# Reordering of the loads, stores and layer-norm statistics across blocks in the final MLP phase (sync and vector streams)

A Trainium2 kernel in raw Bass, reviewed for correctness before it was run.

## The reference

~~~python
import numpy as np
import jax
import jax.numpy as jnp
def _softmax(x, axis=-1):
    return jax.nn.softmax(x, axis=axis)
def _gelu(x):
    return jax.nn.gelu(x, approximate=True)
def _silu(x):
    return jax.nn.silu(x)
def _sigmoid(x):
    return jax.nn.sigmoid(x)
def _layernorm(x, axis=-1, eps=1e-05):
    m = jnp.mean(x, axis=axis, keepdims=True)
    v = jnp.var(x, axis=axis, keepdims=True)
    return (x - m) / jnp.sqrt(v + eps)
def _scatter_add(tgt, idx, src, axis=0):
    return tgt.at[idx].add(src)
def _segment_sum(src, seg, n):
    return jax.ops.segment_sum(src, seg, n)
kernel_name = 'mk_xattn_seq_d2_seqx_r8_9627bb'
def setup_inputs(seed: int=0):
    np.random.seed(seed)
    _w = jnp.asarray
    def _rec_inputs():
        import jax
        import jax.numpy as jnp
        _rk = jax.random.key(seed)
        x = -0.0002928 + 1 * jax.random.normal(jax.random.fold_in(_rk, 1), (64, 64, 256), jnp.float32)
        _lenS = 64 - jax.random.randint(jax.random.fold_in(_rk, 7), (64,), 0, max(1, 64 // 4) + 1, jnp.int32)
        _lenS2 = 64 - jax.random.randint(jax.random.fold_in(_rk, 8), (64,), 0, max(1, 64 // 4) + 1, jnp.int32)
        _ctx_2048P = jax.random.normal(jax.random.fold_in(_rk, 11), (64, 16, 256), jnp.float32)
        _ctx_2048c = jax.random.dirichlet(jax.random.fold_in(_rk, 511), 0.3 * jnp.ones((16,), jnp.float32), (64, 64))
        _ctx_2048t = jnp.einsum('bsk,bkd->bsd', _ctx_2048c, _ctx_2048P)
        _ctx_2048t = _ctx_2048t * jax.lax.rsqrt(jnp.mean(jnp.square(_ctx_2048t)) + 1e-12) * 0.953939
        ctx_2048 = -1.39393e-06 + 0.999914 * (_ctx_2048t + 0.3 * jax.random.normal(jax.random.fold_in(_rk, 611), (64, 64, 256), jnp.float32))
        return (x, ctx_2048)
    x, ctx_2048 = _rec_inputs()
    def _L0_xattn_setup():
        import jax, jax.numpy as jnp
        import numpy as np
        EPS = 1e-05
        def _inorm(x):
            m = jnp.mean(x, axis=-1, keepdims=True)
            v = jnp.var(x, axis=-1, keepdims=True)
            return (x - m) * jax.lax.rsqrt(v + EPS)
        def _conv1x1(W, b, x):
            return jnp.einsum('oc,bct->bot', W, x) + b[None, :, None]
        key = jax.random.key(seed)
        ks = jax.random.split(key, 10)
        B, C, T = (4, 64, 256)
        s = 1.0 / np.sqrt(C)
        return {'x_c': jax.random.normal(ks[0], (B, C, T), jnp.float32), 'x_s': jax.random.normal(ks[1], (B, C, T), jnp.float32), 'Wn': jax.random.normal(ks[2], (C, C), jnp.float32) * s, 'bn': jax.random.normal(ks[3], (C,), jnp.float32) * s, 'Wm': jax.random.normal(ks[4], (C, C), jnp.float32) * s, 'bm': jax.random.normal(ks[5], (C,), jnp.float32) * s, 'Wl': jax.random.normal(ks[6], (C, C), jnp.float32) * s, 'bl': jax.random.normal(ks[7], (C,), jnp.float32) * s, 'Wo': jax.random.normal(ks[8], (C, C), jnp.float32) * s, 'bo': jax.random.normal(ks[9], (C,), jnp.float32) * s}
    _L0_xattn_all = _L0_xattn_setup()
    _L0_xattn_in = {k: v for k, v in _L0_xattn_all.items() if k in ('Wn', 'bn', 'Wm', 'bm', 'Wl', 'bl', 'Wo', 'bo')}
    del _L0_xattn_all
    def _L1_xattn_setup():
        import jax, jax.numpy as jnp
        import numpy as np
        B, Q, S1, S2 = (4, 32, 256, 256)
        D, H, K, F = (256, 16, 128, 1024)
        LN_EPS = 1e-05
        def _layer_norm(x, scale, offset):
            mu = jnp.mean(x, axis=-1, keepdims=True)
            var = jnp.var(x, axis=-1, keepdims=True)
            return (x - mu) * jax.lax.rsqrt(var + LN_EPS) * scale + offset
        def _cross_attention(q_in, kv_in, wq, bq, wk, bk, wv, bv, wo, bo, bias_k, bias_v):
            b, q_len, _ = q_in.shape
            t = kv_in.shape[1]
            qh = (q_in @ wq + bq).reshape(b, q_len, H, K)
            kh = (kv_in @ wk + bk).reshape(b, t, H, K)
            vh = (kv_in @ wv + bv).reshape(b, t, H, K)
            kh = jnp.concatenate([kh, jnp.broadcast_to(bias_k, (b, 1, H, K))], axis=1)
            vh = jnp.concatenate([vh, jnp.broadcast_to(bias_v, (b, 1, H, K))], axis=1)
            scale = jnp.sqrt(jnp.asarray(K, q_in.dtype))
            logits = jnp.einsum('bqhk,bthk->bhqt', qh, kh) / scale
            weights = jax.nn.softmax(logits, axis=-1)
            ctx = jnp.einsum('bhqt,bthk->bqhk', weights, vh).reshape(b, q_len, H * K)
            return ctx @ wo + bo
        def _forward(x, xf_1, xf_2, ln1_scale, ln1_offset, wq1, bq1, wk1, bk1, wv1, bv1, wo1, bo1, bias_k1, bias_v1, ln2_scale, ln2_offset, wq2, bq2, wk2, bk2, wv2, bv2, wo2, bo2, bias_k2, bias_v2, ln_mlp_scale, ln_mlp_offset, w_fc1, b_fc1, w_fc2, b_fc2):
            res = x
            h = _layer_norm(x, ln1_scale, ln1_offset)
            x = res + _cross_attention(h, xf_1, wq1, bq1, wk1, bk1, wv1, bv1, wo1, bo1, bias_k1, bias_v1)
            res = x
            h = _layer_norm(x, ln2_scale, ln2_offset)
            x = res + _cross_attention(h, xf_2, wq2, bq2, wk2, bk2, wv2, bv2, wo2, bo2, bias_k2, bias_v2)
            h = _layer_norm(x, ln_mlp_scale, ln_mlp_offset)
            h = jax.nn.gelu(h @ w_fc1 + b_fc1, approximate=False) @ w_fc2 + b_fc2
            return x + h
        key = jax.random.key(seed)
        ks = iter(jax.random.split(key, 64))
        def rn(shape, s=0.02):
            return jax.random.normal(next(ks), shape, jnp.float32) * s
        inp = {'x': rn((B, Q, D), 1.0), 'xf_1': rn((B, S1, D), 1.0), 'xf_2': rn((B, S2, D), 1.0)}
        for i in (1, 2):
            inp[f'ln{i}_scale'] = jnp.ones((D,), jnp.float32)
            inp[f'ln{i}_offset'] = jnp.zeros((D,), jnp.float32)
            inp[f'wq{i}'] = rn((D, H * K))
            inp[f'bq{i}'] = jnp.zeros((H * K,), jnp.float32)
            inp[f'wk{i}'] = rn((D, H * K))
            inp[f'bk{i}'] = jnp.zeros((H * K,), jnp.float32)
            inp[f'wv{i}'] = rn((D, H * K))
            inp[f'bv{i}'] = jnp.zeros((H * K,), jnp.float32)
            inp[f'wo{i}'] = rn((H * K, D))
            inp[f'bo{i}'] = jnp.zeros((D,), jnp.float32)
            inp[f'bias_k{i}'] = rn((1, 1, H, K))
            inp[f'bias_v{i}'] = rn((1, 1, H, K))
        inp['ln_mlp_scale'] = jnp.ones((D,), jnp.float32)
        inp['ln_mlp_offset'] = jnp.zeros((D,), jnp.float32)
        inp['w_fc1'] = rn((D, F))
        inp['b_fc1'] = jnp.zeros((F,), jnp.float32)
        inp['w_fc2'] = rn((F, D))
        inp['b_fc2'] = jnp.zeros((D,), jnp.float32)
        return inp
    _L1_xattn_all = _L1_xattn_setup()
    _L1_xattn_in = {k: v for k, v in _L1_xattn_all.items() if k in ('ln1_scale', 'ln1_offset', 'wq1', 'bq1', 'wk1', 'bk1', 'wv1', 'bv1', 'wo1', 'bo1', 'bias_k1', 'bias_v1', 'ln2_scale', 'ln2_offset', 'wq2', 'bq2', 'wk2', 'bk2', 'wv2', 'bv2', 'wo2', 'bo2', 'bias_k2', 'bias_v2', 'ln_mlp_scale', 'ln_mlp_offset', 'w_fc1', 'b_fc1', 'w_fc2', 'b_fc2')}
    del _L1_xattn_all
    return {'x': x, 'ctx_2048': ctx_2048, 'L0_xattn_Wn': _L0_xattn_in['Wn'], 'L0_xattn_bn': _L0_xattn_in['bn'], 'L0_xattn_Wm': _L0_xattn_in['Wm'], 'L0_xattn_bm': _L0_xattn_in['bm'], 'L0_xattn_Wl': _L0_xattn_in['Wl'], 'L0_xattn_bl': _L0_xattn_in['bl'], 'L0_xattn_Wo': _L0_xattn_in['Wo'], 'L0_xattn_bo': _L0_xattn_in['bo'], 'L1_xattn_ln1_scale': _L1_xattn_in['ln1_scale'], 'L1_xattn_ln1_offset': _L1_xattn_in['ln1_offset'], 'L1_xattn_wq1': _L1_xattn_in['wq1'], 'L1_xattn_bq1': _L1_xattn_in['bq1'], 'L1_xattn_wk1': _L1_xattn_in['wk1'], 'L1_xattn_bk1': _L1_xattn_in['bk1'], 'L1_xattn_wv1': _L1_xattn_in['wv1'], 'L1_xattn_bv1': _L1_xattn_in['bv1'], 'L1_xattn_wo1': _L1_xattn_in['wo1'], 'L1_xattn_bo1': _L1_xattn_in['bo1'], 'L1_xattn_bias_k1': _L1_xattn_in['bias_k1'], 'L1_xattn_bias_v1': _L1_xattn_in['bias_v1'], 'L1_xattn_ln2_scale': _L1_xattn_in['ln2_scale'], 'L1_xattn_ln2_offset': _L1_xattn_in['ln2_offset'], 'L1_xattn_wq2': _L1_xattn_in['wq2'], 'L1_xattn_bq2': _L1_xattn_in['bq2'], 'L1_xattn_wk2': _L1_xattn_in['wk2'], 'L1_xattn_bk2': _L1_xattn_in['bk2'], 'L1_xattn_wv2': _L1_xattn_in['wv2'], 'L1_xattn_bv2': _L1_xattn_in['bv2'], 'L1_xattn_wo2': _L1_xattn_in['wo2'], 'L1_xattn_bo2': _L1_xattn_in['bo2'], 'L1_xattn_bias_k2': _L1_xattn_in['bias_k2'], 'L1_xattn_bias_v2': _L1_xattn_in['bias_v2'], 'L1_xattn_ln_mlp_scale': _L1_xattn_in['ln_mlp_scale'], 'L1_xattn_ln_mlp_offset': _L1_xattn_in['ln_mlp_offset'], 'L1_xattn_w_fc1': _L1_xattn_in['w_fc1'], 'L1_xattn_b_fc1': _L1_xattn_in['b_fc1'], 'L1_xattn_w_fc2': _L1_xattn_in['w_fc2'], 'L1_xattn_b_fc2': _L1_xattn_in['b_fc2']}
def reference(x, ctx_2048, L0_xattn_Wn, L0_xattn_bn, L0_xattn_Wm, L0_xattn_bm, L0_xattn_Wl, L0_xattn_bl, L0_xattn_Wo, L0_xattn_bo, L1_xattn_ln1_scale, L1_xattn_ln1_offset, L1_xattn_wq1, L1_xattn_bq1, L1_xattn_wk1, L1_xattn_bk1, L1_xattn_wv1, L1_xattn_bv1, L1_xattn_wo1, L1_xattn_bo1, L1_xattn_bias_k1, L1_xattn_bias_v1, L1_xattn_ln2_scale, L1_xattn_ln2_offset, L1_xattn_wq2, L1_xattn_bq2, L1_xattn_wk2, L1_xattn_bk2, L1_xattn_wv2, L1_xattn_bv2, L1_xattn_wo2, L1_xattn_bo2, L1_xattn_bias_k2, L1_xattn_bias_v2, L1_xattn_ln_mlp_scale, L1_xattn_ln_mlp_offset, L1_xattn_w_fc1, L1_xattn_b_fc1, L1_xattn_w_fc2, L1_xattn_b_fc2):
    import jax
    import jax.numpy as jnp
    def _L0_xattn_ref(x_c, x_s, Wn, bn, Wm, bm, Wl, bl, Wo, bo):
        import jax, jax.numpy as jnp
        import numpy as np
        EPS = 1e-05
        def _inorm(x):
            m = jnp.mean(x, axis=-1, keepdims=True)
            v = jnp.var(x, axis=-1, keepdims=True)
            return (x - m) * jax.lax.rsqrt(v + EPS)
        def _conv1x1(W, b, x):
            return jnp.einsum('oc,bct->bot', W, x) + b[None, :, None]
        Mn = _conv1x1(Wn, bn, _inorm(x_c))
        Mm = _conv1x1(Wm, bm, _inorm(x_s))
        A = jax.nn.softmax(jnp.einsum('bct,bcs->bts', Mn, Mm), axis=-1)
        Ml = _conv1x1(Wl, bl, x_s)
        Mo = jnp.einsum('bcs,bts->bct', Ml, A)
        return _conv1x1(Wo, bo, Mo) + x_c
    def _L1_xattn_ref(x, xf_1, xf_2, ln1_scale, ln1_offset, wq1, bq1, wk1, bk1, wv1, bv1, wo1, bo1, bias_k1, bias_v1, ln2_scale, ln2_offset, wq2, bq2, wk2, bk2, wv2, bv2, wo2, bo2, bias_k2, bias_v2, ln_mlp_scale, ln_mlp_offset, w_fc1, b_fc1, w_fc2, b_fc2):
        import jax, jax.numpy as jnp
        import numpy as np
        B, Q, S1, S2 = (4, 32, 256, 256)
        D, H, K, F = (256, 16, 128, 1024)
        LN_EPS = 1e-05
        def _layer_norm(x, scale, offset):
            mu = jnp.mean(x, axis=-1, keepdims=True)
            var = jnp.var(x, axis=-1, keepdims=True)
            return (x - mu) * jax.lax.rsqrt(var + LN_EPS) * scale + offset
        def _cross_attention(q_in, kv_in, wq, bq, wk, bk, wv, bv, wo, bo, bias_k, bias_v):
            b, q_len, _ = q_in.shape
            t = kv_in.shape[1]
            qh = (q_in @ wq + bq).reshape(b, q_len, H, K)
            kh = (kv_in @ wk + bk).reshape(b, t, H, K)
            vh = (kv_in @ wv + bv).reshape(b, t, H, K)
            kh = jnp.concatenate([kh, jnp.broadcast_to(bias_k, (b, 1, H, K))], axis=1)
            vh = jnp.concatenate([vh, jnp.broadcast_to(bias_v, (b, 1, H, K))], axis=1)
            scale = jnp.sqrt(jnp.asarray(K, q_in.dtype))
            logits = jnp.einsum('bqhk,bthk->bhqt', qh, kh) / scale
            weights = jax.nn.softmax(logits, axis=-1)
            ctx = jnp.einsum('bhqt,bthk->bqhk', weights, vh).reshape(b, q_len, H * K)
            return ctx @ wo + bo
        def _forward(x, xf_1, xf_2, ln1_scale, ln1_offset, wq1, bq1, wk1, bk1, wv1, bv1, wo1, bo1, bias_k1, bias_v1, ln2_scale, ln2_offset, wq2, bq2, wk2, bk2, wv2, bv2, wo2, bo2, bias_k2, bias_v2, ln_mlp_scale, ln_mlp_offset, w_fc1, b_fc1, w_fc2, b_fc2):
            res = x
            h = _layer_norm(x, ln1_scale, ln1_offset)
            x = res + _cross_attention(h, xf_1, wq1, bq1, wk1, bk1, wv1, bv1, wo1, bo1, bias_k1, bias_v1)
            res = x
            h = _layer_norm(x, ln2_scale, ln2_offset)
            x = res + _cross_attention(h, xf_2, wq2, bq2, wk2, bk2, wv2, bv2, wo2, bo2, bias_k2, bias_v2)
            h = _layer_norm(x, ln_mlp_scale, ln_mlp_offset)
            h = jax.nn.gelu(h @ w_fc1 + b_fc1, approximate=False) @ w_fc2 + b_fc2
            return x + h
        return _forward(x, xf_1, xf_2, ln1_scale, ln1_offset, wq1, bq1, wk1, bk1, wv1, bv1, wo1, bo1, bias_k1, bias_v1, ln2_scale, ln2_offset, wq2, bq2, wk2, bk2, wv2, bv2, wo2, bo2, bias_k2, bias_v2, ln_mlp_scale, ln_mlp_offset, w_fc1, b_fc1, w_fc2, b_fc2)
    x = _L0_xattn_ref(x, ctx_2048, L0_xattn_Wn, L0_xattn_bn, L0_xattn_Wm, L0_xattn_bm, L0_xattn_Wl, L0_xattn_bl, L0_xattn_Wo, L0_xattn_bo)
    x = _L1_xattn_ref(x, ctx_2048, ctx_2048, L1_xattn_ln1_scale, L1_xattn_ln1_offset, L1_xattn_wq1, L1_xattn_bq1, L1_xattn_wk1, L1_xattn_bk1, L1_xattn_wv1, L1_xattn_bv1, L1_xattn_wo1, L1_xattn_bo1, L1_xattn_bias_k1, L1_xattn_bias_v1, L1_xattn_ln2_scale, L1_xattn_ln2_offset, L1_xattn_wq2, L1_xattn_bq2, L1_xattn_wk2, L1_xattn_bk2, L1_xattn_wv2, L1_xattn_bv2, L1_xattn_wo2, L1_xattn_bo2, L1_xattn_bias_k2, L1_xattn_bias_v2, L1_xattn_ln_mlp_scale, L1_xattn_ln_mlp_offset, L1_xattn_w_fc1, L1_xattn_b_fc1, L1_xattn_w_fc2, L1_xattn_b_fc2)
    return x
_drawn_inputs = setup_inputs
def setup_inputs(seed=0):
    import zlib
    import numpy as np
    out = dict(_drawn_inputs(seed))
    spreads = {'L1_xattn_ln1_scale': (1.0, 0.6),
     'L1_xattn_ln1_offset': (0.0, 0.8),
     'L1_xattn_bq1': (0.0, 0.8),
     'L1_xattn_bk1': (0.0, 2.0),
     'L1_xattn_bv1': (0.0, 0.1),
     'L1_xattn_bo1': (0.0, 0.1),
     'L1_xattn_ln2_scale': (1.0, 0.6),
     'L1_xattn_ln2_offset': (0.0, 0.8),
     'L1_xattn_bq2': (0.0, 0.8),
     'L1_xattn_bk2': (0.0, 2.0),
     'L1_xattn_bv2': (0.0, 0.1),
     'L1_xattn_bo2': (0.0, 0.1),
     'L1_xattn_ln_mlp_scale': (1.0, 0.6),
     'L1_xattn_ln_mlp_offset': (0.0, 0.8),
     'L1_xattn_b_fc1': (0.0, 0.349),
     'L1_xattn_b_fc2': (0.0, 0.1)}
    factors = {'L0_xattn_bm': 64.0,
     'L1_xattn_wq1': 8.0,
     'L1_xattn_wk1': 8.0,
     'L1_xattn_bias_k1': 64.0,
     'L1_xattn_bias_v1': 64.0,
     'L1_xattn_wq2': 8.0,
     'L1_xattn_wk2': 8.0,
     'L1_xattn_bias_k2': 64.0,
     'L1_xattn_bias_v2': 64.0}
    for name, (base, spread) in spreads.items():
        noise = np.random.default_rng([zlib.crc32(name.encode()), seed]).standard_normal(out[name].shape)
        drawn = base * np.exp(spread * noise) if base else spread * noise
        out[name] = jnp.asarray(drawn.astype(out[name].dtype))
    for name, factor in factors.items():
        out[name] = (out[name] * factor).astype(out[name].dtype)
    return out
~~~

## The kernel before

This version passed the check below.

Parts that the change does not touch are left out, as marked.

~~~python
import concourse.bass as bass
from concourse import mybir
F32 = mybir.dt.float32
F32R = mybir.dt.float32r
ACT = mybir.ActivationFunctionType
ALU = mybir.AluOpType
AX = mybir.AxisListType
P = 128
BATCH, Q, D = 64, 64, 256
H, K, F = 16, 128, 1024
LAYERS = 2
TOK = 512
BLOCKS = BATCH * Q // TOK
PAIRS = TOK // P
DC = D // P
HG = 4
GROUPS = H // HG
SLOTS = GROUPS * PAIRS
KEYS = Q + 1
FT = F // P
EPS = 1e-5
SCALE = float(K) ** -0.5
ZPAIRS = BATCH // 2
ZUN = 4
def projections(slot, last):
    if slot < 12:
        uses = ([("Q", slot + 4, 0)], [("K", slot + 4, 0)], [("V", slot + 3, 0)])
# ... lines 28 to 33 left out
    else:
        uses = ([("Q", 3, 1)], [("K", 3, 1)], [("V", 2, 1)])
    return [[u for u in part if not (last and u[2])] for part in uses]
PROLOGUE = [("X", 0, 0), ("X", 1, 0), ("X", 2, 0), ("X", 3, 0), ("Q", 0, 0), ("K", 0, 0), ("Q", 1, 0), ("V", 0, 0),
            ("K", 1, 0), ("Q", 2, 0), ("K", 2, 0), ("V", 1, 0), ("Q", 3, 0), ("K", 3, 0), ("V", 2, 0)]
def bank_plan(uses, first_bank, before):
# ... lines 40 to 44 left out
    return plan
def block_plan(last):
    uses = [u for s in range(SLOTS) for part in projections(s, last) for u in part]
    return bank_plan(uses, len(PROLOGUE) % 2, [("K", 3, 0), ("V", 2, 0)])
def ge(engine, sem, value):
    if isinstance(value, int) and value <= 0:
        return
    engine.wait_ge(sem, value)
# ... lines 53 to 68 left out
def build(nc, x, ctx, zw, zb, wq, wk, wv, wo, rows, ln, bo, w1, w2, b1, b2, out):
    base = (nc.sbuf_base + 31) // 32 * 32
    sp = Space(nc, base)
    WSZ = DC * H * K * 4
# ... lines 73 to 85 left out
    shared_end += DC * TOK * 4
    x_st, _ = sp.put("x_st", [P, PAIRS, D])
    kv_st, _ = sp.put("kv_st", [P, PAIRS, D])
    ln_bc, _ = sp.put("ln_bc", [P, 2, D])
    s_sb, s_at = sp.put("s_sb", [P, HG, KEYS])
# ... lines 91 to 147 left out
    ps_pr = [nc.alloc_psum_tensor(f"ps_pr{i}", [P, 512], F32) for i in range(2)]
    ps_l = nc.alloc_psum_tensor("ps_l", [P, 2, 512], F32)
    ps_t = nc.alloc_psum_tensor("ps_t", [P, 512], F32)
    ps_c = nc.alloc_psum_tensor("ps_c", [P, 512], F32)
    ps_o = [nc.alloc_psum_tensor(f"ps_o{i}", [P, 512], F32) for i in range(2)]
    scr = nc.dram_tensor("x_scratch", (3 * BLOCKS, TOK, D), F32, kind="Internal").ap()
# ... lines 154 to 159 left out
    t_done pt_ev pv_done cxhi_done cxlo_done o_done pbt_done pbt_ev fin_done xout_done layer_end
    m_w1ld m_w2ld m_bld m_lnld m_w1h m_w2h m_w1 m_w2 m_b1t m_b1 m_xld m_rld m_sto m_st m_mv m_eps m_rs m_xn m_aff m_xh m_x m_xhi m_xlo
    m_fc1 m_gelu m_ghi m_glo m_fc2 m_res m_out""".split()
    S = type("Semaphores", (), {n: nc.alloc_semaphore(n) for n in names})
# ... lines 164 to 168 left out
    w_ok = {"q": S.wq_ok, "k": S.wk_ok, "v": S.wv_ok, "o": S.wo_ok}
    tok = lambda a: a.rearrange("(j p) d -> p j d", p=P)
    xp = x.rearrange("(i p) d -> i p d", p=P)
    cp = ctx.rearrange("(i p) d -> i p d", p=P)
    cb = ctx.rearrange("(b t) d -> b t d", t=TOK)
    ob = out.rearrange("(b t) d -> b t d", t=TOK)
    sp_pairs = scr.rearrange("b (j p) d -> (b j) p d", p=P)
    def evac_of(use, gb):
        kind, idx, nxt = use
        sem = {"Q": S.q_ev, "K": S.k_ev, "V": S.v_ev, "X": S.x_ev}[kind]
        return sem, (gb + nxt) * (4 if kind == "X" else SLOTS) + idx + 1
    with nc.Block() as block:
        @block.sync
        def _(e):
# ... lines 183 to 205 left out
            for n in "qkvo":
                load_w(n, 0)
            with e.Fori(0, ZPAIRS // ZUN - 1) as g:
                for k in range(ZUN):
                    z_store(g * ZUN + k, k)
                    z_load(g * ZUN + ZUN + k, k)
            for k in range(ZUN):
                z_store(ZPAIRS - ZUN + k, k)
            def load_x(gb):
                e.dma_start(x_st[:], tok(scr[gb])).then_inc(S.x_ld, 16)
            def store_out(gb):
                e.wait_ge(S.xout_done, gb + 1)
                e.dma_start(tok(scr[gb + BLOCKS]), x_st[:]).then_inc(S.x_st_ok, 16)
            def sp_block(gb, b, first, last):
                if not first:
                    store_out(gb - 1)
                if not last:
                    if not first:
                        e.wait_ge(S.x_st_ok, gb * 16)
                    else:
                        e.wait_ge(S.x_mm, gb * 4 + 2)
                    load_x(gb + 1)
                    e.wait_ge(S.x_mm, gb * 4 + 4)
                    e.dma_start(kv_st[:], tok(cb[b + 1])).then_inc(S.kv_ld, 16)
                    e.wait_ge(S.x_mm, gb * 4 + 6)
                else:
                    e.wait_ge(S.x_st_ok, gb * 16)
                e.dma_start(x_st[:], tok(scr[gb])).then_inc(S.res_ld, 16)
            for layer in range(LAYERS):
                g0 = layer * BLOCKS
                if layer == 0:
                    for k in range(2):
                        e.wait_ge(z_so[k], 16 * ZPAIRS // 2)
                else:
                    e.wait_ge(S.x_st_ok, g0 * 16)
                load_x(g0)
                e.dma_start(kv_st[:], tok(cb[0])).then_inc(S.kv_ld, 16)
                if layer:
                    load_layer_constants(layer)
                sp_block(g0, 0, True, False)
                with e.Fori(1, BLOCKS - 1) as b:
                    sp_block(b + g0, b, False, False)
                sp_block(g0 + BLOCKS - 1, BLOCKS - 1, False, True)
                gl = (g0 + BLOCKS) * 16
                if layer + 1 < LAYERS:
                    e.wait_ge(S.q_mm, gl)
                    load_w("q", layer + 1)
                    e.wait_ge(S.k_mm, gl)
                    load_w("k", layer + 1)
                    e.wait_ge(S.v_mm, gl)
                    load_w("v", layer + 1)
                    e.wait_ge(S.layer_end, layer + 2)
                    load_w("o", layer + 1)
                else:
                    e.wait_ge(S.q_mm, gl)
                    e.dma_start(w1_raw[:], w1.rearrange("(c p) n -> p c n", p=P)).then_inc(S.m_w1ld, 16)
                    e.dma_start(w2_raw[:], w2.rearrange("(c p) n -> p c n", p=P)).then_inc(S.m_w2ld, 16)
                    e.wait_ge(S.v_mm, gl)
                    e.dma_start(b1_rows[:], b1).then_inc(S.m_bld, 16)
                    e.dma_start(b2_bc[:], b2.partition_broadcast(P)).then_inc(S.m_bld, 16)
                    e.dma_start(mln_bc[:], ln[LAYERS].partition_broadcast(P)).then_inc(S.m_lnld, 16)
                store_out(g0 + BLOCKS - 1)
            e.wait_ge(S.x_st_ok, LAYERS * BLOCKS * 16)
            e.wait_ge(S.layer_end, LAYERS + 1)
            m0 = LAYERS * BLOCKS
            e.dma_start(kv_st[:], tok(scr[m0])).then_inc(S.m_xld, 16)
            e.dma_start(x_st[:], tok(scr[m0])).then_inc(S.m_rld, 16)
            def m_store(b):
                e.wait_ge(S.m_out, b * 2 + 2)
                e.dma_start(tok(ob[b]), x_st[:]).then_inc(S.m_sto, 16)
                e.wait_ge(S.m_sto, b * 16 + 16)
            with e.Fori(0, BLOCKS - 1) as b:
                e.wait_ge(S.m_x, b * 2 + 2)
                e.dma_start(kv_st[:], tok(scr[b + (m0 + 1)])).then_inc(S.m_xld, 16)
                m_store(b)
                e.dma_start(x_st[:], tok(scr[b + (m0 + 1)])).then_inc(S.m_rld, 16)
            m_store(BLOCKS - 1)
        @block.gpsimd
        def _(e):
            e.memset(z_w[:], 0.0).then_inc(S.z_zero, 1)
            e.memset(ident[:], 0.0).then_inc(S.consts_ok, 1)
            e.memset(p_sb[:], 0.0).then_inc(S.consts_ok, 1)
            e.memset(pbt_sb[:], 0.0).then_inc(S.consts_ok, 1)
            e.memset(bw_sb[:], 0.0).then_inc(S.consts_ok, 1)
            e.memset(pb_sb[:], 1.0).then_inc(S.consts_ok, 1)
            e.memset(onehot[:], 0.0).then_inc(S.consts_ok, 1)
            e.memset(mhalf[:], -0.5).then_inc(S.consts_ok, 1)
            e.memset(z_mn[:], 0.0).then_inc(S.consts_ok, 1)
            e.wait_ge(S.consts_ok, 8)
            e.memset(onehot[:, H:H + 1], 1.0).then_inc(S.consts_ok, 1)
            e.affine_select(out=ident[:], in_=ident[:], compare_op=ALU.not_equal, fill=1.0, base=0,
                            pattern=[[-1, P]], channel_multiplier=1).then_inc(S.ident_ok, 1)
            def z_rstd(i, par):
                ge_apart(e, S.z_mvd, i + 1, S.apart_pool)
                e.tensor_scalar(z_rs[:, par, :], z_mv[:, par, :, 1], EPS, None, ALU.add).then_inc(S.z_eps, 1)
                e.wait_ge(S.z_eps, i + 1)
                e.tensor_tensor(z_rs[:, par, :], z_rs[:, par, :], mhalf[:, 0:2], ALU.pow).then_inc(S.z_rsd, 1)
            with e.Fori(0, ZPAIRS // 2) as g:
                for k in range(2):
                    z_rstd(g * 2 + k, k)
            def rstd_of(n):
                ge_apart(e, S.mv_done, n, S.apart_pool)
                e.tensor_scalar(rstd[:], mv[:, :, 1], EPS, None, ALU.add).then_inc(S.eps_done, 1)
                e.wait_ge(S.eps_done, n)
                e.tensor_tensor(rstd[:], rstd[:], mhalf[:], ALU.pow).then_inc(S.rs_done, 1)
            def affine(n):
                e.wait_ge(S.xn_done, n)
                e.tensor_tensor(x_st[:], x_st[:], ln_bc[:, 0:1, :].to_broadcast([P, PAIRS, D]), ALU.mult).then_inc(S.aff_done, 1)
                e.wait_ge(S.aff_done, n)
                e.tensor_tensor(x_st[:], x_st[:], ln_bc[:, 1:2, :].to_broadcast([P, PAIRS, D]), ALU.add).then_inc(S.xh_done, 1)
            def bias_columns(hg):
                par = hg % 2
                e.tensor_copy(k_sb[:, par, :, :, Q], bkey_c[:, HG * hg:HG * hg + HG].unsqueeze(2)
                              .to_broadcast([P, HG, 2 * PAIRS])).then_inc(S.bias_col, 1)
            def pool_block(gb, first, last):
                for hg in (1, 2):
                    if not (first and hg == 1):
                        ge_apart(e, S.qk_done, gb * SLOTS + PAIRS * (hg - 1), S.apart_pool)
                    bias_columns(hg)
                if not last:
                    rstd_of(gb + 2)
                ge_apart(e, S.qk_done, gb * SLOTS + PAIRS * 2, S.apart_pool)
                bias_columns(3)
                if not last:
                    affine(gb + 2)
                    ge_apart(e, S.qk_done, gb * SLOTS + PAIRS * 3, S.apart_pool)
                    bias_columns(0)
            with e.Fori(0, LAYERS) as layer:
                g0 = layer * BLOCKS
                e.wait_ge(S.layer_end, layer + 1)
                rstd_of(g0 + 1)
                e.wait_ge(S.lnb_ld, layer * 16 + 16)
                affine(g0 + 1)
                ge_apart(e, S.prm_ok, layer + 1, S.apart_pool)
                bias_columns(0)
                pool_block(g0, True, False)
                with e.Fori(1, BLOCKS - 1) as b:
                    pool_block(b + g0, False, False)
                pool_block(g0 + (BLOCKS - 1), False, True)
            def m_norm(n):
                ge_apart(e, S.m_mv, n, S.apart_pool)
# ... lines 347 to 349 left out
                e.wait_ge(S.m_xn, n)
                e.tensor_tensor(kv_st[:], kv_st[:], mln_bc[:, 0:1, :].to_broadcast([P, PAIRS, D]), ALU.mult).then_inc(S.m_aff, 1)
                e.wait_ge(S.m_aff, n)
                e.tensor_tensor(kv_st[:], kv_st[:], mln_bc[:, 1:2, :].to_broadcast([P, PAIRS, D]), ALU.add).then_inc(S.m_xh, 1)
            def m_residual(n):
                e.wait_ge(S.m_rld, n * 16)
                e.tensor_tensor(x_st[:], x_st[:], b2_bc[:].unsqueeze(1).to_broadcast([P, PAIRS, D]), ALU.add).then_inc(S.m_res, 1)
            e.wait_ge(S.m_lnld, 16)
            e.wait_ge(S.m_bld, 32)
            m_norm(1)
            with e.Fori(0, BLOCKS - 1) as b:
                m_norm(b + 2)
                m_residual(b + 1)
            m_residual(BLOCKS)
        @block.scalar
        def _(e):
# ... lines 366 to 400 left out
            for k in range(ZUN):
                z_step(k, k, k > 0, True)
            with e.Fori(1, ZPAIRS // ZUN - 1) as g:
                for k in range(ZUN):
                    z_step(g * ZUN + k, k, True, True)
            for k in range(ZUN):
                z_step(ZPAIRS - ZUN + k, k, True, k < ZUN - 1)
            z_ptev(ZPAIRS - 1)
            plans = {last: block_plan(last) for last in (False, True)}
            first_plan = bank_plan(PROLOGUE, 0, [])
            def evac(use, bank, gb):
# ... lines 412 to 426 left out
            def act_slot(gb, s, first, plan, uses, work=True):
                B = gb * SLOTS
# ... lines 429 to 431 left out
                for u in uses[0]:
                    evac(u, plan[u][0], gb)
                if not (first and s == 0) and s < 17:
                    e.wait_ge(S.t_done, B + s)
                    if not (first and s == 1):
                        e.wait_ge(S.pv_done, B + (s - 1))
                    e.activation(pt_sb[:], ps_t[:], ACT.Copy).then_inc(S.pt_ev, 1)
# ... lines 439 to 442 left out
                for u in uses[1]:
                    evac(u, plan[u][0], gb)
                if not (first and s == 0) and s < 17:
                    e.wait_ge(S.pv_done, B + s)
                    if not (first and s == 1):
                        e.wait_ge(S.o_done, B + (s - 1))
                    e.activation(cx_hi[:], ps_c[:], ACT.Copy).then_inc(S.cxhi_done, 1)
                for u in uses[2]:
                    evac(u, plan[u][0], gb)
            def act_block(gb, first, last):
                for s in range(SLOTS):
                    act_slot(gb, s, first, plans[last], projections(s, last))
            with e.Fori(0, LAYERS) as layer:
                g0 = layer * BLOCKS
                for n in "qkvo":
# ... lines 458 to 462 left out
                act_block(g0, True, False)
                with e.Fori(1, BLOCKS - 1) as b:
                    act_block(b + g0, False, False)
                act_block(g0 + (BLOCKS - 1), False, True)
# ... lines 467 to 471 left out
            def m_xhi(b, i):
                e.wait_ge(S.m_x, b * 2 + (i + 1))
                e.activation(h_hi[:, :, 256 * i:256 * i + 256], ps_pr[i][:].rearrange("p (c t) -> p c t", c=DC), ACT.Copy).then_inc(S.m_xhi, 1)
            def m_gelu(b, first):
                for j in range(FT):
                    e.wait_ge(S.m_fc1, b * FT + (j + 1))
                    if not (first and j < 2):
                        e.wait_ge(S.m_glo, b * FT + (j - 1))
                    e.activation(g_raw[:, j % 2, :], ps_pr[j % 2][:], ACT.Gelu, bias=b1_c[:, j:j + 1]).then_inc(S.m_gelu, 1)
# ... lines 481 to 483 left out
            m_gelu(0, True)
            with e.Fori(1, BLOCKS) as b:
                m_xhi(b, 0)
                m_xhi(b, 1)
                m_gelu(b, False)
        @block.vector
        def _(e):
# ... lines 491 to 543 left out
            for k in range(ZUN):
                z_step(k, k, 0, k > 0, True)
            with e.Fori(1, ZPAIRS // ZUN - 1) as g:
                for k in range(ZUN):
                    z_step(g * ZUN + k, k, g, True, True)
# ... lines 549 to 552 left out
            z_final(ZPAIRS - 1, ZUN - 1, 16 * ((ZPAIRS - 1) // 2))
            plans = {last: block_plan(last) for last in (False, True)}
            first_plan = bank_plan(PROLOGUE, 0, [])
            def evac(use, bank, gb):
# ... lines 557 to 567 left out
            def ln_stats(gb, p):
                if p == 0:
                    e.wait_ge(S.x_ld, gb * 16 + 16)
                ins = e.bn_stats(st6[:, p, :], x_st[:, p, :])
                if p == PAIRS - 1:
                    ins.then_inc(S.st_done, 1)
# ... lines 574 to 578 left out
            def ln_normalise(gb):
                e.wait_ge(S.rs_done, gb + 1)
                for p in range(PAIRS):
                    ins = e.tensor_scalar(x_st[:, p, :], x_st[:, p, :], mv[:, p, 0:1], rstd[:, p:p + 1], ALU.subtract, ALU.mult)
                ins.then_inc(S.xn_done, 1)
            def x_out(gb):
                e.wait_ge(S.fin_done, gb + 1)
                e.wait_ge(S.res_ld, gb * 16 + 16)
                for i in range(2):
                    dst = x_st[:, 2 * i:2 * i + 2, :].rearrange("p a d -> p (a d)")
                    ins = e.tensor_tensor(dst, ps_o[i][:], dst, ALU.add)
                ins.then_inc(S.xout_done, 1)
# ... lines 591 to 593 left out
            def dve_slot(gb, s, first, last, plan, uses, work=True):
                B = gb * SLOTS
                if work:
# ... lines 597 to 607 left out
                    ins.then_inc(S.sub_done, 1)
                if s == 1 and not first:
                    x_out(gb - 1)
                if work:
# ... lines 612 to 615 left out
                    e.wait_ge(S.rec_done, B + (s + 1))
                    if not (first and s == 0):
                        e.wait_ge(S.t_done, B + s)
                    for b in range(2):
                        r = slice(64 * b, 64 * b + 64)
                        e.tensor_tensor(p_sb[r, :, 64 * b:64 * b + 64], s_sb[r, :, 0:Q],
                                        rc[r, :].unsqueeze(2).to_broadcast([64, HG, Q]), ALU.mult)
                    if s == 0 and not first:
                        e.wait_ge(S.pbt_done, gb)
                    e.tensor_tensor(pb_sb[:, p, HG * hg:HG * hg + HG], s_sb[:, :, Q], rc, ALU.mult).then_inc(S.norm_done, 1)
                for u in uses[0] + uses[1]:
                    evac(u, plan[u][0], gb)
                if not (first and s == 0):
                    e.wait_ge(S.cxhi_done, B + s)
                    e.tensor_tensor(cx_lo[:], ps_c[:], cx_hi[:].bitcast(F32), ALU.subtract).then_inc(S.cxlo_done, 1)
                for u in uses[2]:
                    evac(u, plan[u][0], gb)
                if work and not last:
                    if 4 <= s < 8:
                        ln_stats(gb + 1, s - 4)
                    elif s == 8:
                        ln_mean(gb + 1)
                    elif s == 9:
                        ln_normalise(gb + 1)
            def dve_block(gb, first, last):
                for s in range(SLOTS):
                    dve_slot(gb, s, first, last, plans[last], projections(s, last))
            def split_low(n, layer):
                e.wait_ge(w_hi_ok[n], layer + 1)
                e.tensor_tensor(w_lo[n][:], w_raw[n][:], w_hi[n][:].bitcast(F32), ALU.subtract).then_inc(w_ok[n], 1)
            with e.Fori(0, LAYERS) as layer:
                g0 = layer * BLOCKS
                for p in range(PAIRS):
                    ln_stats(g0, p)
                ln_mean(g0)
                ln_normalise(g0)
                e.wait_ge(S.rows_t, layer + 1)
                e.tensor_copy(prm[:], ps_c[:, 0:5 * H]).then_inc(S.prm_ok, 1)
                e.memset(lmat[:], 0.0).then_inc(S.l_zero, 1)
                e.wait_ge(S.l_zero, layer + 1)
                e.wait_ge(S.prm_ok, layer + 1)
                e.tensor_tensor(lmat[:].rearrange("p h c -> p (h c)")[:, 0:H * (H + 1):H + 2],
                                prm[:, 3 * H:4 * H], prm[:, 4 * H:5 * H], ALU.subtract)
                e.tensor_copy(lmat[:, :, H], prm[:, 4 * H:5 * H]).then_inc(S.lmat_ok, 1)
                for n in "qkvo":
                    split_low(n, layer)
                for u in PROLOGUE:
                    evac(u, first_plan[u][0], g0)
                e.wait_ge(S.bw_mm, layer + 1)
                e.tensor_copy(bw_sb[0:H + 1, :], ps_c[0:H + 1, 0:D]).then_inc(S.bw_ok, 1)
                dve_block(g0, True, False)
                with e.Fori(1, BLOCKS - 1) as b:
                    dve_block(b + g0, False, False)
                gl = g0 + (BLOCKS - 1)
                dve_block(gl, False, True)
                dve_slot(gl, SLOTS, False, True, None, [[], [], []], work=False)
                x_out(gl)
            def m_stats(b):
                e.wait_ge(S.m_xld, b * 16 + 16)
                for p in range(PAIRS):
                    ins = e.bn_stats(st6[:, p, :], kv_st[:, p, :])
                ins.then_inc(S.m_st, 1)
                ge_apart(e, S.m_st, b + 1, S.apart_dve)
                for p in range(PAIRS):
                    ins = e.bn_aggr(mv[:, p, :], st6[:, p, :])
                ins.then_inc(S.m_mv, 1)
            def m_normalise(b):
                e.wait_ge(S.m_rs, b + 1)
                for p in range(PAIRS):
                    ins = e.tensor_scalar(kv_st[:, p, :], kv_st[:, p, :], mv[:, p, 0:1], rstd[:, p:p + 1], ALU.subtract, ALU.mult)
                ins.then_inc(S.m_xn, 1)
            def m_xlo(b):
                for i in range(2):
                    t = 256 * i
                    e.wait_ge(S.m_xhi, b * 2 + (i + 1))
                    e.tensor_tensor(h_lo[:, :, t:t + 256], ps_pr[i][:].rearrange("p (c t) -> p c t", c=DC),
                                    h_hi[:, :, t:t + 256].bitcast(F32), ALU.subtract).then_inc(S.m_xlo, 1)
            def m_split(b, j):
                e.wait_ge(S.m_gelu, b * FT + (j + 1))
                e.tensor_copy(g_hi[:, j, :], g_raw[:, j % 2, :]).then_inc(S.m_ghi, 1)
                e.wait_ge(S.m_ghi, b * FT + (j + 1))
                e.tensor_tensor(g_lo[:, j, :], g_raw[:, j % 2, :], g_hi[:, j, :].bitcast(F32), ALU.subtract).then_inc(S.m_glo, 1)
            def m_outs(b):
                e.wait_ge(S.m_res, b + 1)
                for i in range(2):
                    e.wait_ge(S.m_fc2, b * 2 + (i + 1))
                    dst = x_st[:, 2 * i:2 * i + 2, :].rearrange("p a d -> p (a d)")
                    e.tensor_tensor(dst, ps_o[i][:], dst, ALU.add).then_inc(S.m_out, 1)
            m_stats(0)
            m_normalise(0)
            e.wait_ge(S.m_w1h, 1)
            e.tensor_tensor(w1_lo[:], w1_raw[:], w1_hi[:].bitcast(F32), ALU.subtract).then_inc(S.m_w1, 1)
            e.wait_ge(S.m_w2h, 1)
            e.tensor_tensor(w2_lo[:], w2_raw[:], w2_hi[:].bitcast(F32), ALU.subtract).then_inc(S.m_w2, 1)
            e.wait_ge(S.m_b1t, 1)
            e.tensor_copy(b1_c[:], ps_c[:, 0:FT]).then_inc(S.m_b1, 1)
            m_xlo(0)
            def m_block(b, first, last):
                for j in range(FT):
                    m_split(b, j)
                    if j == 0 and not last:
                        m_stats(b + 1)
                    if j == 3 and not last:
                        m_normalise(b + 1)
                if not last:
                    m_xlo(b + 1)
                m_outs(b)
            with e.Fori(0, BLOCKS - 1) as b:
                m_block(b, False, False)
            m_block(BLOCKS - 1, False, True)
        @block.tensor
        def _(e):
            e.wait_ge(S.ident_ok, 1)
            e.wait_ge(S.z_wld, 16 * 16)
            for n in range(4):
                ins = e.transpose(ps_pr[0][:, P * n:P * n + P], z_w[:, n, :], ident[:])
            ins.then_inc(S.z_wt_mm, 1)
            e.wait_ge(S.z_wt_ev, 1)
            e.matmul(ps_pr[1][:, 0:P], z_w[:, 2, :], z_wt[:, 3, :], start=True, stop=True)
            e.matmul(ps_pr[1][:, P:P + 1], z_wt[:, 3, :], z_b[:, 2:3], start=True, stop=True).then_inc(S.z_wl_mm, 1)
            e.wait_ge(S.z_wl_ev, 1)
            e.wait_ge(S.z_bias, 1)
            def z_project(i, k, first):
                e.wait_ge(S.z_norm_x, i + 1)
                e.matmul(ps_pr[0][:, 0:256], z_wt[:, 0, :], z_xn[:], start=True, stop=True)
                e.matmul(ps_pr[0][:, 256:512], z_wt[:, 1, :], z_sn[:], start=True, stop=True).then_inc(S.z_s1, 1)
                if not first:
                    e.wait_ge(S.z_v_ev, i)
                for sc in range(2):
                    ins = e.matmul(ps_pr[1][:, P * sc:P * sc + P], z_s[:, k, P * sc:P * sc + P], z_wt[:, 2, :], start=True, stop=True)
                ins.then_inc(S.z_vmm, 1)
            def z_logits(i, first):
                e.wait_ge(S.z_m_ev, i + 1)
                for b in range(2):
                    if not first:
                        e.wait_ge(S.z_exp, i * 2 + (b - 1))
                    for tc in range(2):
                        ins = e.matmul(ps_l[:, b, 256 * tc:256 * tc + 256], z_mn[:, b, P * tc:P * tc + P], z_mm[:], start=True, stop=True)
                    ins.then_inc(S.z_l, 1)
            def z_transposes(i, par, first):
                for b in range(2):
                    e.wait_ge(S.z_normd, i * 2 + (b + 1))
                    if not first:
                        e.wait_ge(z_pt_ev[b], i)
                    dst = ps_t if b == 0 else ps_c
                    for sc in range(2):
                        for tc in range(2):
                            o = 256 * sc + P * tc
                            ins = e.transpose(dst[:, o:o + P], z_p[:, par, b, tc, P * sc:P * sc + P], ident[:])
                    ins.then_inc(S.z_t, 1)
            def z_values(i, k, first):
                for b in range(2):
                    e.wait_ge(z_pt_ev[b], i + 1)
                if not first:
                    e.wait_ge(S.z_outd, i)
                for b in range(2):
                    for sc in range(2):
                        ins = e.matmul(ps_o[0][64 * b:64 * b + 64, 0:256], z_v[:, k, sc, 64 * b:64 * b + 64], z_pt[:, b, sc, :],
                                       start=(sc == 0), stop=(sc == 1))
                ins.then_inc(S.z_pv, 1)
            def z_step(i, k, prev, prev_first, nxt):
                z_logits(i, not prev)
                if nxt:
                    z_project(i + 1, (k + 1) % ZUN, False)
                if prev:
                    z_transposes(i - 1, (k - 1) % 2, prev_first)
                    z_values(i - 1, (k - 1) % ZUN, prev_first)
            z_project(0, 0, True)
            for k in range(ZUN):
                z_step(k, k, k > 0, k == 1, True)
            with e.Fori(1, ZPAIRS // ZUN - 1) as g:
                for k in range(ZUN):
                    z_step(g * ZUN + k, k, True, False, True)
            for k in range(ZUN):
                z_step(ZPAIRS - ZUN + k, k, True, False, k < ZUN - 1)
            z_transposes(ZPAIRS - 1, 1, False)
            z_values(ZPAIRS - 1, ZUN - 1, False)
            plans = {last: block_plan(last) for last in (False, True)}
            first_plan = bank_plan(PROLOGUE, 0, [])
            def three(dst, pairs, inc=None):
# ... lines 796 to 800 left out
            def project(use, plan, gb):
# ... lines 802 to 808 left out
                if kind == "X":
                    src = x_st if idx < 2 else kv_st
                    if idx == 0:
                        e.wait_ge(S.xh_done, n + 1)
# ... lines 813 to 833 left out
            def o_slot(gb, s, first):
                hg, p = s // PAIRS % GROUPS, s % PAIRS
                B = gb * SLOTS
                e.wait_ge(S.cxlo_done, B + (s + 1))
                if s == 0 and not first:
                    e.wait_ge(S.xout_done, gb)
                dst = ps_o[p // 2][:, D * (p % 2):D * (p % 2) + D]
                for hh in range(HG):
                    head = HG * hg + hh
                    col = slice(P * hh, P * hh + P)
                    for n, (a, b) in enumerate(((cx_hi, w_hi["o"]), (cx_hi, w_lo["o"]), (cx_lo, w_hi["o"]))):
                        ins = e.matmul(dst, a[:, col], b[:, head, :], start=(hg == 0 and p % 2 == 0 and hh == 0 and n == 0),
                                       stop=False, skip_group_check=True)
                ins.then_inc(S.o_done, 1)
            def pe_slot(gb, s, first, plan, uses, work=True):
                B = gb * SLOTS
                hg, p, par = s // PAIRS, s % PAIRS, s // PAIRS % 2
                if work:
                    if p == 0:
                        e.wait_ge(S.q_ev, B + (PAIRS * hg + HG))
                        e.wait_ge(S.k_ev, B + (PAIRS * hg + HG))
                        e.wait_ge(S.bias_col, gb * GROUPS + (hg + 1))
                    if not (first and s == 0):
                        e.wait_ge(S.sub_done, B + s)
                    for hh in range(HG):
# ... lines 859 to 861 left out
                    ins.then_inc(S.qk_done, 1)
                if not (first and s < 2):
                    o_slot(gb if s >= 2 else gb - 1, s - 2 if s >= 2 else s + 14, first)
                if s == SLOTS + 1 or (s == 1 and not first):
                    for pp in range(PAIRS):
                        ins = e.matmul(ps_o[pp // 2][:, D * (pp % 2):D * (pp % 2) + D], pbt_sb[:, P * pp:P * pp + P], bw_sb[:],
                                       start=False, stop=True, skip_group_check=True)
                    ins.then_inc(S.fin_done, 1)
                for u in uses[0]:
                    project(u, plan, gb)
                if not (first and s == 0) and s <= SLOTS:
                    e.wait_ge(S.norm_done, B + s)
                    if not (first and s == 1):
                        e.wait_ge(S.pt_ev, B + (s - 1))
                    for hh in range(HG):
# ... lines 877 to 882 left out
                for u in uses[1]:
                    project(u, plan, gb)
                if not (first and s == 0) and s <= SLOTS:
                    e.wait_ge(S.pt_ev, B + s)
                    e.wait_ge(S.v_ev, B + s)
# ... lines 888 to 894 left out
                for u in uses[2]:
                    project(u, plan, gb)
            def pe_block(gb, first, last):
                for s in range(SLOTS):
                    pe_slot(gb, s, first, plans[last], projections(s, last))
            e.wait_ge(S.z_outd, ZPAIRS)
            e.transpose(ps_c[0:P, 0:P], ident[:], ident[:]).then_inc(S.layer_end, 1)
            with e.Fori(0, LAYERS) as layer:
                g0 = layer * BLOCKS
                e.wait_ge(S.rows_ld, layer * 16 + 16)
                e.transpose(ps_c[:, 0:5 * H], rows_sb[0:5 * H, :], ident[0:5 * H, 0:5 * H]).then_inc(S.rows_t, 1)
                for u in PROLOGUE:
                    if u[1] == 0 and u[0] in "QKV":
                        e.wait_ge(w_ok[u[0].lower()], layer + 1)
                    project(u, first_plan, g0)
# ... lines 910 to 912 left out
                for h in range(H):
                    for n, w in enumerate((w_hi["o"], w_lo["o"])):
                        e.matmul(ps_c[0:H + 1, 0:D], lmat[:, h, :], w[:, h, :].bitcast(F32), start=(h == 0 and n == 0), stop=False)
                e.matmul(ps_c[0:H + 1, 0:D], onehot[:], bo_row[:], start=False, stop=True).then_inc(S.bw_mm, 1)
                e.wait_ge(S.bw_ok, layer + 1)
                pe_block(g0, True, False)
                with e.Fori(1, BLOCKS - 1) as b:
                    pe_block(b + g0, False, False)
                gl = g0 + (BLOCKS - 1)
# ... lines 922 to 928 left out
            def m_transposes(b, first):
                e.wait_ge(S.m_xh, b + 1)
                for i in range(2):
                    if not first:
                        e.wait_ge(S.m_gelu, b * FT + (i - 1))
                    for c in range(DC):
                        for j in range(2):
                            o = 256 * c + P * j
                            ins = e.transpose(ps_pr[i][:, o:o + P], kv_st[:, 2 * i + j, P * c:P * c + P], ident[:])
                    ins.then_inc(S.m_x, 1)
            def m_block(b, first, last):
                for j in range(FT):
                    if j < 2:
# ... lines 942 to 945 left out
                    three(ps_pr[j % 2][:], [((w1_hi[:, c, col], w1_lo[:, c, col]), (h_hi[:, c, :], h_lo[:, c, :])) for c in range(DC)], S.m_fc1)
                if not last:
                    m_transposes(b + 1, False)
                e.wait_ge(S.m_glo, b * FT + FT)
# ... lines 950 to 958 left out
            e.wait_ge(S.m_w2, 1)
            m_block(0, True, False)
            with e.Fori(1, BLOCKS - 1) as b:
                m_block(b, False, False)
            m_block(BLOCKS - 1, False, True)
def kernel(**inputs):
    import numpy as np
    import concourse.bacc as bacc
    from concourse.bass_utils import run_bass_kernel_spmd
    a = {k: np.asarray(v) for k, v in inputs.items()}
# ... lines 969 to 971 left out
    arrays = {
# ... lines 973 to 984 left out
        "w2": w("w_fc2"),
        "b1": w("b_fc1").reshape(FT, P),
        "b2": w("b_fc2"),
    }
    arrays = {k: np.ascontiguousarray(v) for k, v in arrays.items()}
    nc = bacc.Bacc("TRN2", target_bir_lowering=False, num_devices=1)
    args = {k: nc.dram_tensor(k, v.shape, mybir.dt.from_np(v.dtype), kind="ExternalInput").ap() for k, v in arrays.items()}
    out = nc.dram_tensor("out", (BATCH * Q, D), F32, kind="ExternalOutput").ap()
# ... lines 993 to 996 left out
~~~

## The change

The MLP phase should prepare its layer norm one block further ahead. The sync queue loads the next normalisation input into `kv_st` before it stores the previous block's output and reloads the residual into `x_st`. The vector engine then takes the statistics of block b+2 at the end of block b and normalises block b+1 right after the first GELU split. Transposes and the next fc1 should therefore wait less on loads and on the rstd chain.

~~~diff
--- before.py
+++ after.py
@@ -273,13 +273,19 @@
             def m_store(b):
                 e.wait_ge(S.m_out, b * 2 + 2)
                 e.dma_start(tok(ob[b]), x_st[:]).then_inc(S.m_sto, 16)
                 e.wait_ge(S.m_sto, b * 16 + 16)
-            with e.Fori(0, BLOCKS - 1) as b:
-                e.wait_ge(S.m_x, b * 2 + 2)
-                e.dma_start(kv_st[:], tok(scr[b + (m0 + 1)])).then_inc(S.m_xld, 16)
-                m_store(b)
-                e.dma_start(x_st[:], tok(scr[b + (m0 + 1)])).then_inc(S.m_rld, 16)
+            def m_load(b):
+                e.wait_ge(S.m_x, b * 2)
+                e.dma_start(kv_st[:], tok(scr[b + m0])).then_inc(S.m_xld, 16)
+            def m_residual(b):
+                m_store(b - 1)
+                e.dma_start(x_st[:], tok(scr[b + m0])).then_inc(S.m_rld, 16)
+            m_load(1)
+            with e.Fori(1, BLOCKS - 1) as b:
+                m_load(b + 1)
+                m_residual(b)
+            m_residual(BLOCKS - 1)
             m_store(BLOCKS - 1)
         @block.gpsimd
         def _(e):
             e.memset(z_w[:], 0.0).then_inc(S.z_zero, 1)
@@ -709,21 +715,23 @@
             e.tensor_tensor(w2_lo[:], w2_raw[:], w2_hi[:].bitcast(F32), ALU.subtract).then_inc(S.m_w2, 1)
             e.wait_ge(S.m_b1t, 1)
             e.tensor_copy(b1_c[:], ps_c[:, 0:FT]).then_inc(S.m_b1, 1)
             m_xlo(0)
-            def m_block(b, first, last):
+            m_stats(1)
+            def m_block(b, b1, b2):
                 for j in range(FT):
                     m_split(b, j)
-                    if j == 0 and not last:
-                        m_stats(b + 1)
-                    if j == 3 and not last:
+                    if j == 0 and b1:
                         m_normalise(b + 1)
-                if not last:
+                if b1:
                     m_xlo(b + 1)
+                if b2:
+                    m_stats(b + 2)
                 m_outs(b)
-            with e.Fori(0, BLOCKS - 1) as b:
-                m_block(b, False, False)
-            m_block(BLOCKS - 1, False, True)
+            with e.Fori(0, BLOCKS - 2) as b:
+                m_block(b, True, True)
+            m_block(BLOCKS - 2, True, False)
+            m_block(BLOCKS - 1, False, False)
         @block.tensor
         def _(e):
             e.wait_ge(S.ident_ok, 1)
             e.wait_ge(S.z_wld, 16 * 16)
~~~

## The check

The check is the build for the chip, then a run in the instruction-level simulator with its race detector on. The run must end, and the outputs must be finite and agree with the reference within bounds. The ways it can end:

A. it passes
B. a data race: two accesses to the same memory (SBUF, PSUM or DRAM) that nothing orders, a PSUM bank conflict among them
C. a semaphore race: a wait that different increments can meet, or an increment or clear that is not ordered with a wait and can change what the wait sees
D. deadlock or hang: instructions wait on each other for ever, whether the build finds the cycle, the simulator stops, or the run times out
E. NaN or inf turns up in an output or on the way
F. wrong values: finite, but they differ from the reference by more than the check allows
G. a read of memory that was never written or still holds another tile's data, or an access out of bounds
H. the build refuses the kernel: no space, an operand or instruction that the hardware rules do not allow, or a check of the builder such as low-precision accumulation
I. the chip stops the program with an error

## The review, before the run

`BLOCKS` is 8 and `FT` is 8. Blocks are numbered 0 to 7 below.

**Trip counts.**
- Sync loads block 0, then `m_load(1)`, then `m_load(b + 1)` for b = 1..6. That is blocks 0..7, and `m_xld` ends at 128.
- `scr[b + m0]` covers 16..23 of 24 entries.
- `x_st` is loaded for block 0, then by `m_residual(1..6)` and `m_residual(7)`. `m_rld` ends at 128.
- Stores are `m_store(0..6)` through `m_residual`, then `m_store(7)`.
- Vector statistics are 0, 1, then b+2 for b = 0..5. Normalise is 0, then 1..7. `m_xlo` is 0, then 1..7.
- GpSimd still runs `m_norm(1..8)` and `m_residual(1..8)`, so every count matches.

**`kv_st` reuse.** `m_load(b)` waits `S.m_x, b * 2`, which means both transpose groups of blocks 0..b-1 have finished. Those transposes follow `m_xh`, which follows the affine, normalise and statistics of the same block. The overwrite therefore follows every reader and in-place writer. The old loop used the same threshold, and only the position in the sync queue moved.

**`mv`, `st6`, `rstd`.** These are single buffers and statistics now run earlier, so this is the place that deserves the least trust.
- `m_stats(b + 2)` rewrites `mv` at the end of block b. GpSimd's read of `mv` for block b+1 precedes `m_rs` = b+2, which `m_normalise(b + 1)` waited for at j == 0 of that block.
- Normalise's own reads of `mv` are also closed. `m_stats(b + 2)` waits for load b+2, which follows transposes of b+1, then `m_xh`, then `m_xn` = b+2.
- `rstd` for the next block is written only after `m_norm` has passed `e.wait_ge(S.m_xn, n)`.
- The early `m_stats(1)` follows `m_normalise(0)`, and load 1 waits `m_x >= 2`.

**Deadlock.** The new vector wait is `m_stats(b + 2)` ahead of `m_outs(b)`.
- It needs load b+2, which waits for transposes of b+1. PE issues those after fc1 of b and before fc2 of b.
- Those transposes need `m_xh` = b+2, hence normalise of b+1, already issued at j == 0. They also need GELU counts 8b+7 and 8b+8, whose splits precede the statistics.
- Ahead of load b+2, the sync queue holds `m_store(b - 1)`, which needs `m_outs(b - 1)` from the previous vector block.
- GpSimd issues norm b+2 before residual b+1. Its `m_mv >= b+2` was produced in vector block b-1, or in the preamble for b = 0.
- Sync's `m_load(b + 1)` ahead of `m_store(b - 1)` needs transposes of b, which precede fc2 of b-1. No step depends on the store it now precedes.
- In the preamble, `m_stats(1)` needs only transposes of block 0, and `m_xlo(0)` already depends on those.

**`x_st`.** The load of block b follows `m_store(b - 1)`, which waits for `m_out` = 2b and then for `m_sto` = 16b. GpSimd adds the bias after `m_rld >= 16(b+1)`, and `m_outs` waits `m_res`. This is safe.

**`g_hi`/`g_lo`, `ps_o`, `ps_pr`.** `m_outs(b)` still ends the vector block, so split 0 of b+1 follows both fc2 groups of b. `m_xlo(b + 1)` still follows all eight splits. Bank order is unchanged.

**Semaphores.** All are monotone. The Trainium skill's page "DMA: Bandwidth & Descriptors" warns against two DMAs in flight on one semaphore. Here `m_xld` load b+1 starts only after load b was consumed, and `m_rld` loads are separated by the store of the same buffer. A `kv_st` load may overlap an output store, but they use different semaphores and memory.

**Build.** `ob[b - 1]` is a loop index with a negative constant, and it stays in 0..5 because the loop starts at 1. `store_out(gb - 1)` already uses a decremented index, and waits such as `b * FT + (j - 1)` already carry negative constants. No tile or operand shape changes.

**Numerics.** Arithmetic and operands are identical, and no new buffer is read before its first write.

Chances: A 93%, B 2%, C 1%, D 2%, E 0.3%, F 0.7%, G 0.3%, H 0.6%, I 0.1%.

Forecast: A

## The result

The version passed the check.

## Which parts matter

Each of these was run through the same check:

- the change without its part at lines 277 to 281 (from `with e.Fori(0, BLOCKS - 1) as b:`) of the kernel before: deadlocked ("DeadlockException: Deadlock detected! / simulate(): machine quiescent with 22 timeline(s) still parked — deadlock: /   core 0 I-1694: parked on SemWait { wait: SyncWait { sync_type: semaphore, id: 224, ant_name: Some("m_glo"), wait_mode: sem_ge_reg, wait_value: None, wait_reg: Some("Activation_tmp_1678") }, receive_overhead_ns: 8 }")
- the change without its part at lines 713 to 725 (from `def m_block(b, first, last):`) of the kernel before: passed the check

## Why

**The order of load b+2 and store b.** This is the place the runs decide.

- In the vector stream, `m_block(b, ...)` issues `m_stats(b + 2)` and then `m_outs(b)`. The statistics wait for load b+2 through `e.wait_ge(S.m_xld, b * 16 + 16)`, which is 48 when b = 0.
- In the new sync stream, load 2 is `m_load(b + 1)` in trip 1, ahead of `m_residual(1)`, which holds `m_store(0)`. In general only stores up to b-1 stand ahead of load b+2, and `m_outs(b - 1)` has already issued when the vector engine reaches `m_stats(b + 2)`.
- In the old sync loop, trip 0 loads block 1 and then calls `m_store(0)`. Load 2 comes in trip 1, behind that store.

With the old loop under the new vector code, the vector engine waits for load 2 while `m_outs(0)` stands behind that wait. Sync waits in `m_store(0)` for `m_out` = 2 while load 2 stands behind that wait. The run without the sync part deadlocked, as this predicts.

The message names a wait on `m_glo` in the scalar stream, which is further downstream. That wait takes its value from a register, so it lies inside the loop over blocks, not in `m_gelu(0, True)`. In `m_gelu(1, False)`, j = 0, 1, 2 need `m_glo` of 7, 8, 9. The eight splits of block 0 reach only 8, and the ninth stands behind `m_stats(2)`.

The run without the vector part passed. The sync reorder therefore stands alone, while the vector reorder needs it.

**Where the statistics stand in the vector stream.** Load b+2 needs both transpose groups of b+1.

- Those need `m_xh`, and through it `m_normalise(b + 1)`, which is issued at j == 0.
- The second group also needs `m_gelu` = 8b+8, and that GELU needs `m_glo` = 8b+6. Statistics of b+2 placed before the sixth split would therefore wait for something behind them (not run).
- The code puts them after all eight splits.

**`kv_st`.** `m_load(b)` waits `S.m_x, b * 2`, so both transpose groups of block b-1 are done before the overwrite. They follow the affine steps, the normalise and the statistics of that block. A threshold one lower would let the load overwrite rows that the second group still reads (not run).

**`mv`, `st6` and `rstd`.** All are single buffers.

- `m_stats(b + 2)` waits for load b+2. That load follows transposes of b+1, then `m_xh`, then `m_xn`. Every use of the b+1 statistics is over before they are rewritten.
- GpSimd finishes `m_norm(b + 1)`, including its wait on `m_xn`, before it starts `m_norm(b + 2)`.

**`x_st`.** The reload follows `m_store(b - 1)`, which waits for `m_out` and then for its own `m_sto`.

**Counts.** `m_xld` and `m_rld` each end at 128 over eight loads. Statistics, normalises and `m_xlo` each run for blocks 0 to 7.

**Not settled.** No timing is shown, so any gain in speed is open. The waits in the left-out lines around fc1, fc2 and the rstd code were not visible, although the pass covers them as simulated. Only one of the 22 parked timelines is printed.

## On a chip

A run on the chip is not shown. The Trainium skill's page "VectorE: DVE Perf Modes" reports that a Vector instruction can read stale data from the one just before it; here three other Vector instructions stand between each `bn_stats` and the `bn_aggr` that reads its slice, and `ge_apart(e, S.m_st, b + 1, S.apart_dve)`, whose body is left out, orders the two. Whether the reorder saves time on the chip rests on nothing shown.

## The review in hindsight

The forecast was right. The deciding step was under "Deadlock": "Ahead of load b+2, the sync queue holds `m_store(b - 1)`, which needs `m_outs(b - 1)` from the previous vector block." That is the property the run without the sync part removes. In the old loop the store ahead of load b+2 is `m_store(b)`, and the machine stops.

The review checked that the new pair of orders fits together, but did not say that the vector half cannot stand with the old sync loop. Setting the old loop beside `m_stats(b + 2)` would have shown it.

One sentence is too broad: "No step depends on the store it now precedes." The `x_st` reload does depend on that store. What the argument needs, and what holds, is that nothing leading to the wait in `m_load` depends on it.

Naming `mv` and `st6` as the place of least trust was reasonable for races. The runs put the sharper edge on queue order.

## What to carry to other kernels

When a consumer moves earlier in one engine's stream, list everything that stands ahead of its producer in the other engine's queue, and check that none of it waits for something now behind the consumer. Here one store ahead of the load made the difference between a pass and a deadlock. Two halves of a reorder may depend on each other in one direction only, so try each half against the old version of the other. A deadlock message may name a wait well downstream of the cycle.
